# A change to a kernel

A Trainium2 kernel in raw Bass. Each change is traced through the code before it is run; then its result is given, and at the end why.

## The inputs

From the reference program:

~~~python
kernel_name = 'mk_seq_postln_d1_jaxref_r8_4b2c8f'
~~~

The reference program's inputs, by name, type and shape:

~~~text
L0_attn_hidden: float32 [4, 1024, 128]
L0_attn_norm1_w: float32 [128]
L0_attn_norm2_w: float32 [128]
L0_attn_g_wq: float32 [128, 128]
L0_attn_g_kv_down: float32 [128, 32]
L0_attn_g_k_up: float32 [32, 32]
L0_attn_g_v_up: float32 [32, 32]
L0_attn_g_wo: float32 [128, 128]
L0_attn_l_wq: float32 [128, 128]
L0_attn_l_wk: float32 [128, 32]
L0_attn_l_wv: float32 [128, 32]
L0_attn_l_wo: float32 [128, 128]
L0_ffn_sg_w: float32 [256, 128]
L0_ffn_su_w: float32 [256, 128]
L0_ffn_sd_w: float32 [128, 256]
L0_ffn_router_w: float32 [8, 128]
L0_ffn_routing_bias: float32 [8]
L0_ffn_wg: float32 [8, 256, 128]
L0_ffn_wu: float32 [8, 256, 128]
L0_ffn_wd: float32 [8, 128, 256]
~~~

## The kernel

This version passes the check below. Parts that the changes do not touch are left out, as marked.

~~~python
from contextlib import ExitStack
import concourse.bass as bass
from concourse import mybir
F32 = mybir.dt.float32
U32 = mybir.dt.uint32
F16 = mybir.dt.float16
ALU = mybir.AluOpType
ACT = mybir.ActivationFunctionType
AX = mybir.AxisListType
P = 128
D = 128
HEADS, GROUPS, HD = 16, 4, 8
REP = HEADS // GROUPS
B, S = 4, 1024
TPB = S // P
TILES = B * TPB
WINDOW = 32
CT = 4
# ... lines 19 to 23 left out
VW = 32
EXPERTS, FF = 8, 256
UNITS = (1 + EXPERTS) * FF // P
WEIGHTS = 2 * FF + FF // P * D
EXPERT_LOADS, GLOBAL_LOADS, LOCAL_LOADS = 5, 5, 5
RMS_EPS, LN_EPS = 1e-6, 1e-5
BANK = 512
def nth(steps, name):
    return steps.index(name) + 1
LAYERS = 2
SLOT_COLS = 2 * BANK
RING_SLOTS, PROB_SLOTS = 2, 6
SIDES = 2
LAG, SHUT_LAG, BAND_LAG, MASK_AT = 2, 4, 4, 2
KEYS = 32
BLOCKS_OF_KEYS = S // KEYS
GAIN = 2.0 ** 11
PARTS = 2
QUARTERS = PARTS * PARTS
TURNED = REP + 1
TURNS = 3
LOCAL_STEPS = 2
LAST_LOCALS = 4
# ... lines 47 to 53 stand in the diff
SHARE_CHUNKS = (4, 2, 2)
SHARE_TILES = tuple(CT * n for n in SHARE_CHUNKS)
TILES_SO_FAR = tuple(sum(SHARE_TILES[:n + 1]) for n in range(SHARES))
SHARE_FIRST = (0,) + TILES_SO_FAR[:-1]
POSITIONS = 2 * TILES + EXPERTS
SHARE_ENDS = tuple(2 * tiles - EXPERTS for tiles in TILES_SO_FAR[:-1]) + (POSITIONS,)
SHARE_BEGINS = (0,) + SHARE_ENDS[:-1]
SHARE_POSITIONS = tuple(end - begin for begin, end in zip(SHARE_BEGINS, SHARE_ENDS))
READY_POSITIONS = tuple(SHARE_BEGINS[FINAL] + EXPERTS * (part + 1) for part in range(FINAL)) + (POSITIONS,)
CAPACITY = TILES
X_BLOCKS = EXPERTS * CAPACITY + EXPERTS
LISTS = tuple(EXPERTS * (part + 1) for part in range(SHARES))
LATE = CHUNKS - 2
TO_ROW, FIRST_EXPERT, GAIN_AT, WEIGHT = range(D, D + 4)
ROW = D + 4
SCAN, ENDS = 8, 16
SHIFTS = tuple(tuple(2 ** n for n in range(6) if 2 ** n < tiles) for tiles in SHARE_TILES)
END_SHIFTS = tuple(tuple(2 ** n for n in range(6) if 2 ** n < entries) for entries in LISTS)
ROUTE = [(0, "route_add"), (1, "route_stats"), (2, "route_moments"), (4, "route_power"), (8, "route_token"), (10, "route_turn"), (12, "route_move"), (14, "route_logits"), (15, "route_bias")]
CHOOSE = [(17, "choose_exp"), (18, "choose", "prob"), (19, "choose", "first"), (20, "choose", "second"),
          (21, "choose", "third"), (22, "choose", "weights"), (23, "choose_rank"), (24, "choose", "totals"), (25, "choose", "scan"),
          (26, "choose", "slots"), (27, "choose", "slot1"), (28, "choose", "slot2"), (29, "choose", "blocks"),
          (30, "choose", "ends"), (31, "choose", "starts"), (32, "choose", "past"), (33, "choose", "rows"),
# ... lines 77 to 79 left out
INSIDE = [CHOOSE + SEND,
          CHOOSE[:1] + [(17, "choose", "prob"), (17, "choose", "first"), (20, "choose", "second"), (20, "choose", "third"),
                        (26, "choose", "weights"), (28, "choose_rank"), (34, "choose", "totals"), (34, "choose", "scan"),
                        (35, "choose", "slots"), (35, "choose", "slot1"), (36, "choose", "slot2")]
          + [(46 + i, "send", i) for i in range(SENT_INSIDE)]]
ROUTE_AT = {0: 172, 1: 188, 2: 210, 3: 0, 4: 0, 5: 0}
P_DVE = [["one_plus", "prob", "top1", "is1", "place1", "first1", "mark", "pick1", "others",
         "top2", "is2", "place2", "first2", "pick2", "picks", "total", "inverse", "weight2", "gain", "weight1",
         "totals", "earlier", *(f"scan{n}" for n in SHIFTS[part]), "slot", "slot_start", "base", "chosen1", "slot1",
         "chosen2", "slot2", "index1", "index2", "over", *(["avail"] if part else []),
         *(["early_left", "early_more", "early_first", "second_from"] if part else ["fresh"]),
         *(["mid_left", "mid_first", "third_from"] if part == FINAL else []), *(["rest"] if part else []),
         *(["early_over", "early"] if part < FINAL else []),
         *(f"ends{n}" for n in END_SHIFTS[part]), "start", "gap", "jump", "past", "leap", "block", "place", "row",
         "owners", "expert", "weights_at", "table", *(["clipped", "newly"] if part < FINAL else []),
         *(["taken_first", "taken_rest"] if 0 < part < FINAL else [])] for part in range(SHARES)]
LOCAL_OFFSETS = {3: [2], 4: [2], 5: [2, 6], 6: [2, 6], 7: [2, 6]}
LOCAL_INSIDE = {(b, qt): offsets for b in range(1, B) for qt, offsets in LOCAL_OFFSETS.items()} | {(B - 1, TPB - 1): [2, 6, 10, 14]}
PAUSES = {(1, 3, CT): 38}
CHUNK_ORDER = [(0, 0, 0), (0, 0, 1), (0, 1, 0), (0, 1, 1), (1, 0, 0), (0, 2, 0), (1, 0, 1), (0, 2, 1),
               (1, 1, 0), (0, 3, 0), (1, 1, 1), (0, 3, 1), (1, 2, 0), (1, 2, 1), (1, 3, 0), (1, 3, 1)]
PREPARE = [(0, "square"), (2, "sum"), (3, "invert"), (4, "refine"), (5, "scale"), (8, "turn_tokens"),
           (9, "move_tokens"), (11, "project", 0), (12, "rotate", 0), (14, "project", 1), (15, "rotate", 1),
           (16, "add"), (17, "turn_values"), (18, "move_values"), (18, "square_heads"), (20, "sum_heads"),
           (21, "invert_heads"), (22, "normalise"), (23, "split_heads"), (25, "pair_parts"),
           (28, "turn_parts", 2), (29, "move_parts", 2), (31, "turn_parts", 0), (32, "move_parts", 0),
           (32, "spread_keys"), (34, "turn_parts", 1), (35, "move_parts", 1)]
PREPARE_STEPS, PREPARE_VALUES = 36, 18
SIDE_MOVES = {"turn_tokens": "move_tokens", "project": "rotate", "turn_values": "move_values", "turn_parts": "move_parts",
              "route_turn": "route_move", "route_logits": "route_bias", "choose_rank": "choose"}
SPACING = 14
FIRST_STARTS = (-37, -16)
CLEAR_VALUES_AT, CLEAR_BLOCKS_AT = {-33: 1, -32: 2}, {-31: 0, -15: 1}
ONES_AT, BLOCK_ONES_AT = {-20: 1, -18: 2}, {-6: 0, -4: 1}
BAND_AT, REPEAT_BAND_AT = -36, -31
ROUTE_CONSTANTS_AT, ROUTE_MADE = 20, 11
CONSTANT_NAMES = ("rank", "numbers", "regions", "first_slots", "origins", "origins_twice", "origins_thrice", "multiples")
CONSTANT_SIZES = (EXPERTS, max(SHARE_POSITIONS), EXPERTS, EXPERTS, EXPERTS + 1, 2 * EXPERTS + 1, 3 * EXPERTS + 1, EXPERTS * (CAPACITY + 1))
CONSTANTS = sum(CONSTANT_SIZES)
CLEAR_ROWS_EVERY, ROWS_CLEARED = 8, EXPERTS + 1
BAND_STEPS = 17
FILLED = {0: (1, 0), 1: (1, 1), 3: (2, 0)}
FILL_PAIRS = [c * CT // 2 + pair for c in FILLED for pair in range(CT // 2)]
FILLS = len(FILL_PAIRS)
FILL_BUFFERS = 4
FILL = [(6, "fill_gate", 0), (7, "fill_gated", 0), (12, "fill_hidden", 0), (15, "fill_gate", 1), (16, "fill_gated", 1),
        (18, "fill_gate", 2), (19, "fill_gate", 3), (19, "fill_hidden", 1), (20, "fill_down", 0), (21, "fill_down", 1),
        (22, "fill_gated", 2), (23, "fill_gated", 3), (23, "fill_moved", 0), (23, "fill_moved", 1), (24, "fill_gate", 4),
        (25, "fill_gated", 4), (26, "fill_hidden", 2), (27, "fill_hidden", 3), (32, "fill_gate", 5), (33, "fill_gated", 5),
        (33, "fill_hidden", 4), (34, "fill_hidden", 5), (36, "fill_added", 0), (37, "fill_added", 1)]
FILL_END = [(1, "fill_down", 2), (1, "fill_down", 3), (1, "fill_moved", 2), (1, "fill_moved", 3), (2, "fill_down", 4),
            (2, "fill_down", 5), (2, "fill_moved", 4), (2, "fill_moved", 5), (8, "fill_added", 2), (8, "fill_added", 3),
            (8, "fill_added", 4), (8, "fill_added", 5)]
class Steps:
    def __init__(self, engine, steps, semaphore, value):
        self.engine, self.steps, self.semaphore, self.value = engine, steps, semaphore, value
    def __call__(self, name, instruction, *operands):
        before = self.value(nth(self.steps, name) - 1)
# ... lines 138 to 142 left out
def choice_tiles(sb):
# ... lines 144 to 146 left out
    v["logits"] = [sb(f"route_logits{part}", [P, SHARE_TILES[part], EXPERTS]) for part in range(SHARES)]
# ... lines 148 to 155 left out
def choose(dve, st, v, part, p_dve, ranked, stage):
    step = Steps(dve, P_DVE[part], p_dve, lambda n: n)
    tiles, positions, begin, entries = SHARE_TILES[part], SHARE_POSITIONS[part], SHARE_BEGINS[part], LISTS[part]
# ... lines 159 to 169 left out
    of_stage = slice(begin, begin + positions)
# ... lines 171 to 180 left out
    if stage == "prob":
# ... lines 182 to 184 left out
    if stage == "first":
# ... lines 186 to 191 left out
    if stage == "second":
# ... lines 193 to 196 left out
    if stage == "third":
# ... lines 198 to 200 left out
    if stage == "totals":
        step("totals", dve.tensor_copy, scan[0][:, SCAN:SCAN + tiles, :], ranked[1])
        step("earlier", dve.tensor_copy, slot, ranked[0])
    if stage == "scan":
# ... lines 205 to 207 left out
    if stage == "slots":
# ... lines 209 to 211 left out
    if stage == "slot1":
# ... lines 213 to 216 left out
    if stage == "slot2":
        step("index1", dve.tensor_copy, index[:, of_part, 0], slot1)
        step("index2", dve.tensor_copy, index[:, of_part, 1], slot2)
    if stage == "blocks":
# ... lines 221 to 242 left out
    if stage == "ends":
# ... lines 244 to 246 left out
    if stage == "starts":
# ... lines 248 to 251 left out
    if stage == "past":
# ... lines 253 to 256 left out
    if stage == "rows":
# ... lines 258 to 260 left out
    if stage == "experts":
# ... lines 262 to 269 left out
            if part:
                for n, name in enumerate(("taken_first", "taken_rest")):
                    step(name, dve.tensor_tensor, taken[:, 0:EXPERTS], taken[:, 0:EXPERTS],
                         newly[:, n * EXPERTS:(n + 1) * EXPERTS], ALU.add)
    if stage == "weights":
        step("total", dve.tensor_tensor, total, top1, top2, ALU.add)
        step("inverse", dve.reciprocal, total, total)
        step("weight2", dve.tensor_tensor, marked[:, of_part, WEIGHT], top2, total, ALU.mult)
        step("gain", dve.tensor_tensor, top1, top1, top2, ALU.subtract)
        step("weight1", dve.tensor_tensor, marked[:, of_part, GAIN_AT], top1, total, ALU.mult)
def slot_order():
    order, step, local = [], 0, iter((1, b, qt) for b in range(B) for qt in range(TPB))
    banks, lodging = {}, {}
    def add_local(bank, host=None):
        nonlocal step
        tile = next(local)
        step += PAUSES.get(tile, 0)
        order.append((tile, None, None, step))
        if host is None:
            banks[tile] = bank
        else:
            lodging[tile] = host
    for j, (b, qt) in enumerate((b, qt) for b in range(B) for qt in range(TPB)):
        start, inside = step, list(LOCAL_INSIDE.get((b, qt), []))
# ... lines 294 to 300 stand in the diff
                order.append(((0, b, qt), kt, pair, step))
                step += 1
    left = B * TPB - sum(len(v) for v in LOCAL_INSIDE.values())
    for i in range(left):
        add_local(SIDES + i - (left - SIDES) if i >= left - SIDES else (j + 1 + i) % 2)
        step += 1 if i >= left - LAST_LOCALS else LOCAL_STEPS
    assert next(local, None) is None
    return order, banks, lodging
def attention_layers(nc, st):
    x, ident, ident_half, band, select = (st[k] for k in ("x", "ident", "ident_half", "band", "select"))
    order, banks, lodging = slot_order()
    chunk_number = {chunk: k for k, chunk in enumerate(CHUNK_ORDER)}
    ROUTED = [(2, n * CT // TPB, n % (TPB // CT)) for n in range(LATE)]
    chunk_number.update({chunk: k for k, chunk in enumerate(ROUTED)})
    local_number = {chunk: k for k, chunk in enumerate(c for c in CHUNK_ORDER if c[0] == 1)}
    weighed_in = []
    for n, (tile, kt, pair, step) in enumerate(order):
        if kt is None:
            weighed_in.append((step + BAND_LAG, 0, n, tile, kt))
        elif pair:
            diagonal = kt == tile[2]
            weighed_in.append((step + (SHUT_LAG if diagonal else LAG), diagonal, n - 1, tile, kt))
    weighed_in.sort()
    first_step, last_step, tile_last = {}, {}, {}
    for when, _, _, tile, _ in weighed_in:
        host = lodging.get(tile, tile)
        first_step.setdefault(host, when)
        last_step[host] = tile_last[tile] = when
    hosts = list(last_step)
    hosts.sort(key=last_step.get)
    USES = len(hosts)
    members = [[host] + [tile for tile in lodging if lodging[tile] == host] for host in hosts]
    position = {tile: u for u in range(USES) for tile in members[u]}
    place_of = {tile: k for u in range(USES) for k, tile in enumerate(members[u])}
    members_so_far = [sum(len(members[v]) for v in range(u + 1)) for u in range(USES)]
    adds_so_far = [sum(1 + (len(members[v]) > 1) for v in range(u + 1)) for u in range(USES)]
    bank_of = [banks[host] for host in hosts]
    first_weighed = {u: first_step[host] for u, host in enumerate(hosts)}
    last_weighed = {u: last_step[host] for u, host in enumerate(hosts)}
    slots = [(tile, kt, pair) for tile, kt, pair, _ in order]
    slot_step = [step for _, _, _, step in order]
    weighings = [(tile, kt, n) for _, _, n, tile, kt in weighed_in]
    weigh_at, firsts, lasts, tile_weighed = {}, {}, {}, {}
    for w, (when, _, _, tile, _) in enumerate(weighed_in):
        weigh_at.setdefault(when, []).append(w)
        firsts.setdefault(position[tile], w)
        lasts[position[tile]] = w
        tile_weighed[tile] = w + 1
    for u in range(USES):
        assert weighings[firsts[u]][0] == hosts[u]
    N = len(slots)
    score_at = {s: n for n, s in enumerate(slot_step)}
    shut_at = {s + MASK_AT: n for n, s in enumerate(slot_step) if slots[n][1] == slots[n][0][2]}
    banded_at = {s + MASK_AT: n for n, s in enumerate(slot_step) if slots[n][1] is None}
    shut_number = {n: k for k, n in enumerate(shut_at.values())}
    banded_number = {n: k for k, n in enumerate(banded_at.values())}
    weighing_of = {}
    for w, (tile, kt, n) in enumerate(weighings):
        weighing_of[n] = w
        if kt is not None:
            weighing_of[n + 1] = w
    ot_at, ot_last, ot_free = [], [None] * TURNED_TILES, []
    for u in range(USES):
        at = ot_at[-1] + len(members[u - 1]) if u else 0
        at = at if at + len(members[u]) <= TURNED_TILES else 0
        held = [ot_last[k] for k in range(at, at + len(members[u])) if ot_last[k] is not None]
        ot_at.append(at)
        ot_free.append(max(held) + 1 if held else 0)
# ... lines 369 to 375 stand in the diff
    for u in sorted(range(USES), key=first_weighed.get):
        before[u] = next((v for v in sorted(range(USES), key=first_weighed.get, reverse=True)
                          if bank_of[v] == bank_of[u] and first_weighed[v] < first_weighed[u]), None)
        assert before[u] is None or added_step[before[u]] <= first_weighed[u], (hosts[u], hosts[before[u]])
        assert not ot_free[u] or added_step[ot_free[u] - 1] <= last_weighed[u]
    chosen_after = {sum(SHARE_CHUNKS[:part + 1]) - 1: part for part in range(FINAL)}
    part_of_chunk = [part for part in range(SHARES) for _ in range(SHARE_CHUNKS[part])]
    def stages_beside(starts, route_starts=()):
        beside = {}
        for k, start in enumerate(route_starts):
            for when, *stage in ROUTE + (INSIDE[chosen_after[k]] if k in chosen_after else []):
                beside.setdefault(start + when, []).append((ROUTED[k], *stage))
        for chunk, start in zip(CHUNK_ORDER, starts):
            for when, *stage in PREPARE:
                if stage[0] in ("turn_values", "move_values", "spread_keys") and not chunk[0]:
                    continue
                beside.setdefault(start + when, []).append((chunk, *stage))
        return beside
    def banks_of(starts, route_starts=()):
        bank_for, free_from, beside = {}, [min(starts)] * SIDES, stages_beside(starts, route_starts)
        start_of = dict(zip(CHUNK_ORDER, starts)) | dict(zip(ROUTED, route_starts))
        moved_at = [{tuple(stage): when for when, *stage in PREPARE + ROUTE + (INSIDE[chosen_after[k]] if k in chosen_after else [])}
                    for k in range(LATE)]
        for s in sorted(beside):
            for chunk, *stage in beside[s]:
                if stage[0] not in SIDE_MOVES:
                    continue
                bank = free_from.index(min(free_from))
                if free_from[bank] > s:
                    return None
                k = chunk_number[chunk] if chunk[0] == 2 else 0
                moved = (SIDE_MOVES[stage[0]], *(("totals",) if stage[0] == "choose_rank" else stage[1:]))
                free_from[bank] = start_of[chunk] + moved_at[k][moved] + 1
                bank_for[chunk, *stage] = bank
        return bank_for
    starts = list(FIRST_STARTS)
    for layer, b, c in CHUNK_ORDER[len(starts):]:
        ready = added_step[position[0, b, c * CT + CT - 1]] + 1 if layer else 0
        if layer and b >= 2:
            ready = max(ready, tile_last[1, b - 2, TPB - 1] + 1 - PREPARE_VALUES)
        start = max(starts[-1] + SPACING, ready)
        while banks_of(starts + [start]) is None:
            start += 1
        starts.append(start)
    for chunk, start in zip(CHUNK_ORDER, starts):
        needed = min(slot_step[n] for n, (tile, _, _) in enumerate(slots) if tile[:2] == chunk[:2] and tile[2] // CT == chunk[2])
        assert start + PREPARE_STEPS <= needed, (chunk, start, needed)
    route_starts = []
    for k, (_, b, c) in enumerate(ROUTED):
        start = max(ROUTE_AT[k], added_step[position[1, b, c * CT + CT - 1]] + 1)
        while banks_of(starts, route_starts + [start]) is None:
            start += 1
        route_starts.append(start)
    beside, bank_for = stages_beside(starts, route_starts), banks_of(starts, route_starts)
    fills = {}
    for first, entries in ((starts[-1], FILL), (slot_step[N - LAST_LOCALS], FILL_END)):
        for when, *stage in entries:
            fills.setdefault(first + when, []).append(stage)
    STEPS_ALL = range(min(beside), max(max(beside), max(fills), added_step[-1]) + 1)
    ROPE = ["cosine", "sine_even", "sine_odd", "values"]
    NORM = ["head_sum", "head_mean", "head_square", "head_product", "head_factor", "head_scale", "normed"]
    SUM, SPLITS, PAIRINGS = 6, PARTS, 3
    with ExitStack() as ctx:
        def sb(name, shape, dt=F32):
            return ctx.enter_context(nc.sbuf_tensor(name, shape, dt))
        def ps(name, shape, dt=F32):
            return ctx.enter_context(nc.psum_tensor(name, shape, dt))
        def sem(name):
            return ctx.enter_context(nc.semaphore(name))
        def two(name, shape, dt=F32):
            return [sb(f"{name}{p}", shape, dt) for p in range(2)]
        qs, ks, kd, va, vd = (st[k] for k in ("qs", "ks", "kd", "va", "vd"))
        prob = sb("prob", [P, PROB_SLOTS * SLOT_COLS])
        sums = sb("sums", [P, REP, P // VW, VW])
        rden = sb("rden", [P, REP * P // VW, 1 + LODGERS])
        on = sb("on", [P, 1 + LODGERS, P // VW, REP, HD])
        ot = sb("ot", [P, TURNED_TILES, P])
        ps_s = ps("ps_s", [P, RING_SLOTS * SLOT_COLS])
        ps_v = [ps(f"ps_v{p}", [P, REP, P]) for p in range(2)]
        ps_p = [ps(f"ps_p{p}", [P, BANK]) for p in range(SIDES)]
        def sums_bank(u):
            return ps_v[bank_of[u]][:] if bank_of[u] < 2 else ps_p[bank_of[u] - 2][:].rearrange("p (r q) -> p r q", r=REP)
        def values_of(tile, kb):
            _, b, _ = tile
            first = kb * P + LODGE - place_of[tile] * LODGED
            return st["vd_all"][b % 2][:, first:first + P]
        def scores_at(n, at_col, width):
            first = n % RING_SLOTS * SLOT_COLS + at_col
# ... lines 464 to 467 left out
        def key_blocks(qt):
            blocks = [(4 * qt, 0, 2 * KEYS, 4 * KEYS), (4 * qt + 2, 2 * KEYS, 2 * KEYS, BANK + 8 * KEYS),
                      (4 * qt + 1, KEYS, 2 * KEYS, BANK), (4 * qt + 3, 3 * KEYS, KEYS, 12 * KEYS)]
            return blocks + ([(4 * qt - 1, 0, KEYS, 0)] if qt else [])
        def side_tokens(chunk):
            return ps_p[bank_for[chunk, "turn_tokens"]][:]
        def side_projected(chunk, h):
            return ps_p[bank_for[chunk, "project", h]][:].rearrange("p (t d) -> p t d", t=2)
        def side_values(chunk):
            return ps_p[bank_for[chunk, "turn_values"]][:].rearrange("p (b t d) -> p b t d", b=4, t=CT)
        def side_parts(chunk, j):
            return ps_p[bank_for[chunk, "turn_parts", j]][:].bitcast(F16).rearrange("p (r n) -> p r n", n=2 * P)
# ... lines 480 to 496 left out
        scored, exped, shut, banded, weighed = (sem(n) for n in ("scored", "exped", "shut", "banded", "weighed"))
# ... lines 498 to 511 left out
        R_STEPS = (["sum"] + [f"stats{t}" for t in range(CT)] + [f"moments{t}" for t in range(CT)]
# ... lines 513 to 516 left out
        def after(engine, semaphore, value):
            if value > 0:
                engine.wait_ge(semaphore, value)
# ... lines 520 to 527 left out
        def side_route(chunk):
            return ps_p[bank_for[chunk, "route_turn"]][:]
# ... lines 530 to 534 left out
        def fill_scores(n):
            return ps_s[:, n % RING_SLOTS * SLOT_COLS:(n % RING_SLOTS + 1) * SLOT_COLS]
# ... lines 537 to 545 left out
        def side_logits(chunk):
            return ps_p[bank_for[chunk, "route_logits"]][:, 0:CT * EXPERTS].rearrange("p (t e) -> p t e", e=EXPERTS)
        def side_ranks(chunk):
            tiles = SHARE_TILES[part_of_chunk[chunk_number[chunk]]]
            return ps_p[bank_for[chunk, "choose_rank"]][:, 0:2 * tiles * EXPERTS].rearrange(
                "p (k t e) -> p k t e", k=2, e=EXPERTS)
        def batch_weighed(layer, b):
            return max(tile_weighed[layer, b, qt] for qt in range(TPB))
        def batch_scored(b):
            return max(n for n, (tile, _, _) in enumerate(slots) if tile[1] == b) + 1
# ... lines 556 to 560 left out
        def at_every_step(attend, stages):
            for s in STEPS_ALL:
                attend(s)
                for chunk, name, *where in beside.get(s, []):
                    if name in stages:
                        stages[name](chunk, chunk_number[chunk], *where)
                for name, n in fills.get(s, []):
# ... lines 568 to 571 left out
        def _(sp):
# ... lines 573 to 586 left out
            for k, chunk in enumerate(ROUTED):
                after(sp, r_dve, route_value(k - 1, "sum"))
# ... lines 589 to 591 left out
        def _(pool):
            newest, sent = [], [0] * FINAL
            def issued(semaphore, value):
                newest[:] = [(semaphore, value)]
            def square(chunk, k):
                layer, b, c = chunk
                if layer:
                    pool.wait_ge(added, adds_so_far[position[0, b, c * CT + CT - 1]])
# ... lines 600 to 603 left out
                after(pool, xt_turned, k)
# ... lines 605 to 612 left out
            def add(chunk, k):
                pool.wait_ge(rope, rope_value(k, 1, "sine_odd"))
                after(pool, norm, norm_value(k - 1, "normed"))
                pool.tensor_tensor(roped[:], roped[:], tsin[:], ALU.add).then_inc(roped_ready, 1)
                issued(roped_ready, k + 1)
            def square_heads(chunk, k):
                pool.wait_ge(roped_ready, k + 1)
                after(pool, split, SPLITS * k)
# ... lines 621 to 630 left out
            def spread_keys(chunk, k):
# ... lines 632 to 635 left out
                pool.wait_ge(*newest[0])
                for part in range(FINAL):
                    after(pool, st["dispatched"][part], sent[part])
# ... lines 639 to 672 left out
            def set_block_ones(p):
                pool.wait_ge(blocks_zeroed, 3 * (p + 1))
                pool.wait_ge(*newest[0])
# ... lines 676 to 679 left out
            def shut_later(n):
                pool.wait_ge(exped, n + 1)
# ... lines 682 to 716 left out
            def fill_hidden(n):
                pool.wait_ge(fill_silus, n + 1)
                pool.wait_ge(fill_ups, n + 1)
                after(pool, fill_downs, n - FILL_BUFFERS + 1)
# ... lines 721 to 750 left out
        def _(act):
            def invert(chunk, k):
                act.wait_ge(summed, SUM * k + 2)
                after(act, xn_ready, k)
# ... lines 755 to 765 left out
            def attend(s):
# ... lines 767 to 773 left out
                if s not in score_at:
                    return
                n = score_at[s]
# ... lines 777 to 779 left out
                act.activation(probs_at(n, 0, SLOT_COLS), scores_at(n, 0, SLOT_COLS), ACT.Exp,
                               scale=HD ** -0.5 / GAIN ** 2).then_inc(exped, 1)
            def route_move(chunk, k):
# ... lines 783 to 785 left out
                else:
                    after(act, r_logits, k)
# ... lines 788 to 792 left out
            def fill_gated(n):
# ... lines 794 to 796 left out
                after(act, fill_hiddens, n - FILL_BUFFERS + 1)
# ... lines 798 to 800 left out
            def fill_moved(n):
                act.wait_ge(fill_downs, n + 1)
                if not n:
                    act.wait_ge(weighed, weighing_of[N - LAST_LOCALS - 1] + 1)
# ... lines 805 to 809 left out
        def _(dve):
# ... lines 811 to 827 left out
            def move_tokens(chunk, k):
# ... lines 829 to 833 left out
                after(dve, projected, 2 * k)
                dve.tensor_scalar(xt[:], side_tokens(chunk), st["norm_w"][chunk[0]][:], None, ALU.mult
                                  ).then_inc(xt_ready, 1)
            def rotate(chunk, k, h):
# ... lines 838 to 841 left out
                after(dve, norm, norm_value(k - 1, "normed"))
# ... lines 843 to 857 left out
                if layer:
                    after(dve, values_turned, local_number[chunk])
# ... lines 860 to 891 left out
            def split_heads(chunk, k):
                dve.wait_ge(norm, norm_value(k, "normed"))
                after(dve, turned, TURNS * k)
# ... lines 895 to 898 left out
            def move_parts(chunk, k, j):
# ... lines 900 to 903 left out
                if j == TURNS - 1:
                    if layer:
                        after(dve, keys_out, GROUPS * local_number[chunk])
# ... lines 907 to 917 left out
            def heads_of(u):
                count = len(members[u])
# ... lines 920 to 923 left out
                after(dve, heads_turned, u)
# ... lines 925 to 929 left out
                after(dve, y_ready, ot_free[u])
                dve.transpose(ot[:, ot_at[u]:ot_at[u] + count, :].rearrange("p k q -> p (k q)"),
                              on[:, 0:count].rearrange("p k b r d -> p (k b r d)")).then_inc(heads_turned, 1)
            def add_tokens(u):
                dve.wait_ge(y_ready, u + 1)
                count = len(members[u])
                for first, end in [(0, 1), (1, count)][:1 + (count > 1)]:
                    _, b, qt = members[u][first]
                    of = x[:, b * TPB + qt:b * TPB + qt + end - first, :]
                    dve.tensor_tensor(of, of, sums_bank(u)[:, first:end, :], ALU.add).then_inc(added, 1)
            def band_of(n):
                if not banded_number[n]:
                    dve.wait_ge(band_made, BAND_STEPS)
                dve.wait_ge(exped, n + 1)
                dve.tensor_tensor(probs_at(n, 0, SLOT_COLS), probs_at(n, 0, SLOT_COLS), band[:], ALU.mult
                                  ).then_inc(banded, 1)
            sums_at = {last_weighed[u]: u for u in range(USES)}
            assert len(sums_at) == USES
            def attend(s):
                if s in banded_at:
                    band_of(banded_at[s])
                if s in project_at:
                    add_tokens(project_at[s])
# ... lines 953 to 957 left out
            def route_add(chunk, k):
                _, b, c = chunk
                dve.wait_ge(added, adds_so_far[position[1, b, c * CT + CT - 1]])
                dve.wait_ge(r_loaded, 16 * (k + 1))
                of = x[:, tiles_of(chunk), :]
                route_step(k)("sum", dve.tensor_tensor, of, of, r_in[:], ALU.add)
# ... lines 964 to 984 left out
            def choose_stage(chunk, k, stage):
                part = chosen_after[k]
                if stage == "prob":
                    dve.wait_ge(p_exped[part], 1)
                if stage == "totals":
                    dve.wait_ge(p_ranked[part], 1)
                    dve.wait_ge(route_made, ROUTE_MADE)
                ranked = [side_ranks(chunk)[:, n] for n in range(2)] if stage == "totals" else None
                choose(dve, st, choice, part, p_dve[part], ranked, stage)
            at_every_step(attend, {"sum": sum_squares, "refine": refine_tokens, "move_tokens": move_tokens,
# ... lines 995 to 999 left out
        def _(pe):
# ... lines 1001 to 1005 left out
            def turn_tokens(chunk, k):
                pe.wait_ge(xn_ready, k + 1)
                take_side(bank_for[chunk, "turn_tokens"], xt_ready, k + 1)
# ... lines 1009 to 1011 left out
            def project_tokens(chunk, k, h):
# ... lines 1013 to 1017 left out
                take_side(bank_for[chunk, "project", h], rope, rope_value(k, h, "values"))
# ... lines 1019 to 1023 left out
            def turn_values(chunk, k):
# ... lines 1025 to 1027 left out
                take_side(bank_for[chunk, "turn_values"], values_out, GROUPS * (local_number[chunk] + 1))
# ... lines 1029 to 1032 left out
            def turn_parts(chunk, k, j):
                pe.wait_ge(paired, PAIRINGS * (k + 1))
                take_side(bank_for[chunk, "turn_parts", j], parts_out, turn_value(k, j))
# ... lines 1036 to 1041 left out
                        for r in range(REP):
                            last = pe.transpose(side_parts(chunk, j)[:, r, t * P:(t + 1) * P],
                                                pairs[:, 2 * j + t, r].rearrange("p g i d -> p (g i d)"), ident_half[:])
                last.then_inc(turned, 1)
            def route_turn(chunk, k):
                pe.wait_ge(r_dve, route_value(k, TOKEN))
                take_side(bank_for[chunk, "route_turn"], r_moved, k + 1)
                for t in range(CT):
                    last = pe.transpose(side_route(chunk)[:, t * P:(t + 1) * P], x[:, tiles_of(chunk).start + t, :], ident[:])
                last.then_inc(r_turned, 1)
            def route_logits(chunk, k):
                pe.wait_ge(r_moved, k + 1)
                if not k:
                    pe.wait_ge(st["experts_loaded"], 16 * EXPERT_LOADS)
                take_side(bank_for[chunk, "route_logits"], r_dve, route_value(k, "logit"))
                for t in range(CT):
                    last = pe.matmul(side_logits(chunk)[:, t, :], routed_tokens(k)[:, t, :], st["w_router"][:], start=True, stop=True)
                last.then_inc(r_logits, 1)
            def choose_rank(chunk, k):
                pe.wait_ge(route_made, ROUTE_MADE)
                part = chosen_after[k]
                picks = choice["picks"][:, 0:SHARE_TILES[part], :]
                pe.wait_ge(p_dve[part], picked(part, "picks"))
                take_side(bank_for[chunk, "choose_rank"], p_dve[part], picked(part, "earlier"))
                pe.matmul(side_ranks(chunk)[:, 0], st["earlier"][:], picks, start=True, stop=True)
                pe.matmul(side_ranks(chunk)[:, 1], st["ones"][:], picks, start=True, stop=True).then_inc(p_ranked[part], 1)
            def score(n):
                tile, kt, pair = slots[n]
                layer, b, qt = tile
                if qt % CT == 0 and (kt == qt and pair == 0 or kt is None):
                    chunk = (layer, b, qt // CT)
                    pe.wait_ge(parts_out, TURNS * (chunk_number[chunk] + 1))
                    if layer:
                        pe.wait_ge(keys_out, GROUPS * (local_number[chunk] + 1))
                after(pe, exped, n - RING_SLOTS + 1)
                if n == N - LAST_LOCALS:
                    pe.wait_ge(fill_ups, FILLS)
                if layer:
                    blocks = key_blocks(qt)
                    for m, (kb, at_query, width, at_col) in enumerate(blocks):
                        first = qt * P + at_query
                        last = pe.matmul(scores_at(n, at_col, REP * width).rearrange("p (r q) -> p r q", r=REP),
                                         kd[b % 2][:, kb, :], qs[b % QUERY_BATCHES][:, :, first:first + width], start=True,
                                         stop=True)
                    last.then_inc(scored, 1)
                    return
                for j in range(2):
                    g = 2 * pair + j
                    rows = slice(g * KEYS, (g + 1) * KEYS)
                    last = pe.matmul(scores_at(n, j * BANK, BANK).rearrange("p (r q) -> p r q", r=REP),
                                     ks[b % QUERY_BATCHES][rows, kt * P:(kt + 1) * P], qs[b % QUERY_BATCHES][rows, :, qt * P:(qt + 1) * P],
                                     start=True, stop=True)
                last.then_inc(scored, 1)
            def weigh(w):
                tile, kt, n = weighings[w]
                layer, b, qt = tile
                u = position[tile]
                bank = sums_bank(u)
                if layer:
                    pe.wait_ge(banded, banded_number[n] + 1)
                elif kt == qt:
                    pe.wait_ge(shut, shut_number[n + 1] + 1)
                else:
                    pe.wait_ge(exped, n + 2)
                if qt % CT == 0 and (kt == qt or layer):
                    chunk = (layer, b, qt // CT)
# ... lines 1108 to 1111 left out
                if u == USES - LAST_LOCALS:
# ... lines 1113 to 1115 left out
                elif w == firsts[u] and before[u] is not None:
                    pe.wait_ge(added, adds_so_far[before[u]])
                if layer:
                    blocks = key_blocks(qt)
# ... lines 1120 to 1129 left out
                last.then_inc(weighed, 1)
            def project_heads(u):
                pe.wait_ge(heads_turned, u + 1)
                for k, (layer, _, _) in enumerate(members[u]):
                    last = pe.matmul(sums_bank(u)[:, k, :], ot[:, ot_at[u] + k, :], st["wo"][layer][:], start=True, stop=True)
                last.then_inc(y_ready, 1)
            def fill_gate(n):
                if not n:
                    pe.wait_ge(exped, N - LAST_LOCALS)
                after(pe, fill_ups, n - RING_SLOTS + 1)
                for f in range(2 * FF // P):
                    last = pe.matmul(fill_scores(n)[:, f * 2 * P:(f + 1) * 2 * P], weights[:, f * P:(f + 1) * P], fill_tokens(n),
                                     start=True, stop=True)
                last.then_inc(fill_gates, 1)
            def fill_down(n):
                pe.wait_ge(fill_hiddens, n + 1)
                if not n:
                    pe.wait_ge(added, adds_so_far[USES - LAST_LOCALS - 1])
                after(pe, fill_moves, n - 1)
                hidden = fill_hidden_to[n % FILL_BUFFERS].rearrange("p (f t n) -> p f t n", f=2, t=2)
                for t in range(2):
                    for f in range(2):
                        at_col = 2 * FF + f * D
                        last = pe.matmul(fill_sums(n)[:, t, :], hidden[:, f, t, :], weights[:, at_col:at_col + D], start=f == 0,
                                         stop=f == 1)
                last.then_inc(fill_downs, 1)
            def attend(s):
                if s in score_at:
                    score(score_at[s])
                if s in project_at:
                    project_heads(project_at[s])
                for w in weigh_at.get(s, []):
                    weigh(w)
            at_every_step(attend, {"turn_tokens": turn_tokens, "project": project_tokens, "turn_values": turn_values,
                                   "turn_parts": turn_parts, "route_turn": route_turn, "route_logits": route_logits,
                                   "choose_rank": choose_rank, "fill_gate": fill_gate, "fill_down": fill_down})
PAIRS = POSITIONS // 2
SHARE_PAIRS = tuple(end // 2 for end in SHARE_ENDS)
READY_PAIRS = tuple(end // 2 for end in READY_POSITIONS)
RING = 8
GROUP = 4
SHARED_FIRST = [8, 9, 10, 11]
SHARED_LAST = [12, 13, 14, 15, 4, 5]
SEQUENCE = ([("shared", j) for j in SHARED_FIRST] + [("routed", m) for m in range(PAIRS)] + [("shared", j) for j in SHARED_LAST])
ROUTED_AT = {m: n for n, (kind, m) in enumerate(SEQUENCE) if kind == "routed"}
SHARED_AT = {j: n for n, (kind, j) in enumerate(SEQUENCE) if kind == "shared"}
MARKED_AT = {ROUTED_AT[m] + 2: m // GROUP for m in range(0, PAIRS, GROUP)}
LATE_BEGIN, LATE_AT = 1, 4
PICK_AT = {1: {"blocks": 4, "ends": 4, "starts": 5, "past": 5, "rows": 6, "experts": 6},
           2: {"prob": 8, "first": 8, "second": 9, "third": 9, "weights": 9, "totals": 11, "scan": 11, "slots": 11, "slot1": 12,
               "slot2": 12, "blocks": 13, "ends": 14, "starts": 15, "past": 16, "rows": 17, "experts": 18}}
TURN_AT = {c: SHARED_AT[c * CT // 2] - 3 if c * CT // 2 in SHARED_LAST else SHARED_FIRST.index(c * CT // 2) // 2 - 1
           for c in range(LATE) if c not in FILLED} | {c: LATE_AT + c - LATE for c in range(LATE, CHUNKS)}
LOGITS_AT = LATE_AT + 2
GATHERED_AT = {0: 34, 1: 36, 3: 38, 4: 40, 2: 41, 5: 42, 6: 46, 7: 47}
LAST = 2
IN_TIME = [f for f, when in GATHERED_AT.items() if f not in FILLED and when <= SHARED_AT[2 * f] + LAST]
END_AT = {f: SHARED_AT[2 * f + 1] + LAST if f in IN_TIME else when + 1 for f, when in GATHERED_AT.items()}
# ... lines 1188 to 1192 left out
def expert_phase(nc, ins, out, st):
# ... lines 1194 to 1200 left out
    LATE_STEPS = (["sum"] + [f"stats{t}" for t in range(LATE_TILES)] + [f"moments{t}" for t in range(LATE_TILES)]
                  + ["var_eps", "shift", "logit"])
    with ExitStack() as ctx:
# ... lines 1204 to 1247 left out
        results = sorted(END_AT, key=END_AT.get)
        powers = results
        def after(engine, semaphore, value):
            if value > 0:
                engine.wait_ge(semaphore, value)
        def part_of(m):
            return sum(m >= end for end in SHARE_PAIRS)
        def group_of(m):
            return sum(m >= end for end in READY_PAIRS)
# ... lines 1257 to 1260 left out
        def routed_before(n):
            return sum(kind == "routed" for kind, _ in SEQUENCE[:max(n, 0)])
# ... lines 1263 to 1266 left out
        def beside(n):
            return n > ROUTED_AT[PAIRS - 1] and n % 2 == 1
        def y_of(n):
            return ps_h[:].rearrange("p f t n -> p (f t n)")[:, 0:2 * D].rearrange("p (t d) -> p t d", d=D) if beside(n) else ps_y[:]
        def y_before(n):
            return max([k for k in range(n) if beside(k) == beside(n)], default=-1)
        def turned_at(step):
            return [c for c, when in TURN_AT.items() if when == step]
        TURNED = sorted(TURN_AT, key=TURN_AT.get)
        block = ctx.enter_context(nc.Block())
        @block.sync
        def _(sp):
# ... lines 1279 to 1287 left out
            for m in range(PAIRS):
                if m % GROUP == 0:
                    after(sp, p_dve[part_of(m)], picked(part_of(m), "row"))
# ... lines 1291 to 1294 left out
                after(sp, rows_turned, m - RING + 1)
                after(sp, marks_read, len(MARKS) * ((m - RING) // GROUP + 1))
# ... lines 1297 to 1343 left out
        def _(act):
            def silu(n):
                act.wait_ge(gates, n + 1)
                after(act, hiddens, n - 1)
                act.activation(gated[n % 2][:], gate(n), ACT.Silu).then_inc(silus, 1)
            def move_rows(m):
                act.wait_ge(rows_turned, m + 1)
                after(act, gates, ROUTED_AT[m] - 1)
# ... lines 1352 to 1355 left out
            def move_hidden(n):
                act.wait_ge(h_turned, SEQUENCE[n][1] + 1)
                after(act, downs, n - 1)
# ... lines 1359 to 1364 left out
            def normed(f):
                place = results.index(f)
                act.wait_ge(f_dve[f], nth(END, "shift"))
                after(act, out_stored[place % RESULTS], 16 * (place // RESULTS))
# ... lines 1369 to 1378 left out
            for step in STEPS:
# ... lines 1380 to 1392 left out
                for f in [f for f, when in END_AT.items() if when + END_STEPS[f] == step]:
# ... lines 1394 to 1396 left out
        def _(dve):
# ... lines 1398 to 1407 left out
            def multiply(n):
                dve.wait_ge(silus, n + 1)
                if routed(n):
                    after(dve, h_turned, routed_before(n - 1))
                    to = hidden[n % 2][:]
                else:
                    after(dve, downs, n - 1)
# ... lines 1415 to 1456 left out
            for n in STEPS:
# ... lines 1458 to 1463 left out
                if n == LATE_BEGIN:
                    dve.wait_ge(x_loaded, 16)
                    late_step()("sum", dve.tensor_tensor, x[:, late, :], x[:, late, :], x_in[:], ALU.add)
# ... lines 1467 to 1479 left out
                for part, stage in [(part, stage) for part, at in PICK_AT.items() for stage, when in at.items() if when == n]:
                    if stage == "prob":
                        dve.wait_ge(p_exped[part], 1)
                    if stage == "totals":
                        dve.wait_ge(p_ranked[part], 1)
                    choose(dve, st, choice, part, p_dve[part], [ps_r[:, 1 + k] for k in range(2)], stage)
                for f in [f for f, when in GATHERED_AT.items() if when == n]:
                    combine(f, n)
                for f in [f for f, when in END_AT.items() if when == n]:
# ... lines 1489 to 1492 left out
                for f in [f for f, when in END_AT.items() if when + END_STEPS[f] - 1 == n]:
# ... lines 1494 to 1497 left out
        def _(pe):
# ... lines 1499 to 1510 left out
            def gate_up(n):
# ... lines 1512 to 1516 left out
                after(pe, hiddens, n - 1)
# ... lines 1518 to 1526 left out
            def turn_hidden(n):
                pe.wait_ge(hiddens, n + 1)
                after(pe, h_moved, SEQUENCE[n][1])
# ... lines 1530 to 1540 left out
            def turn_tokens(c):
# ... lines 1542 to 1546 left out
            def down(n):
# ... lines 1548 to 1552 left out
                after(pe, y_out, y_before(n) + 1)
                if beside(n):
# ... lines 1555 to 1563 left out
            for c in turned_at(-1):
                turn_tokens(c)
            for n in STEPS:
# ... lines 1567 to 1574 left out
                for part in [part for part, at in PICK_AT.items() if at.get("weights", -2) + 1 == n]:
# ... lines 1576 to 1585 left out
                for c in turned_at(n):
                    if c >= LATE:
                        pe.wait_ge(l_tokens, CT * (c - LATE + 1))
                    turn_tokens(c)
# ... lines 1590 to 1644 left out
def program(nc, ins, out):
    with ExitStack() as ctx:
# ... lines 1647 to 1676 left out
        for name, size in names.items():
# ... lines 1678 to 1698 left out
def kernel(**inputs):
# ... lines 1700 to 1702 left out
    a = {k.replace("L0_attn_", "").replace("L0_ffn_", ""): np.asarray(v) for k, v in inputs.items()}
# ... lines 1704 to 1729 left out
    arrays = {f"in_{k}": np.ascontiguousarray(v) for k, v in arrays.items()}
    nc = bacc.Bacc("TRN2", target_bir_lowering=False, num_devices=1)
    ins = {k[3:]: nc.dram_tensor(k, v.shape, mybir.dt.from_np(v.dtype), kind="ExternalInput").ap()
           for k, v in arrays.items()}
# ... lines 1734 to 1736 left out
~~~

## The check

Each version is built for the chip and then run in the instruction-level simulator with its race detector on. The run must end, and the outputs must be finite and agree with the reference within bounds. A version can fail by a data race, a semaphore race, a deadlock, NaN or inf, wrong values, a read of memory that it has not written, or a refusal by the build. The simulator fills memory that was never written with NaN and refuses most reads of bytes that still belong to an earlier tile. The race detector takes semaphore waits and drains, with what follows from them, as order. Queue order serves between TensorE's matmuls and transposes, except in the row-tile case below; on another engine it does not order a compute instruction's write after an earlier compute instruction's read, whatever the distance. It also counts as data races, when nothing orders them, two engines on one PSUM bank and 32-partition quadrant, reads included; two matmuls from different row tiles of one tiling mode into one bank and quadrant; and two Pool instructions in which different Q7 cores both read or both write the same 16 partitions, the cores being counted from each operand's start partition. A wait on an engine's compute instruction covers its earlier compute instructions. Most reads of SBUF or PSUM bytes last written under another tensor's name are refused, padding included.

## Change 1, to the kernel above

~~~diff
--- before.py
+++ after.py
@@ -47,7 +47,7 @@
 LODGERS, LODGED = 2, HD + 1
 TURNED_TILES = LODGERS + 2
 LODGE = (LODGERS * LODGED + KEYS - 1) // KEYS * KEYS
-POST, LAST_POST = 3, 2
+POST, LODGERS_POST, LAST_POST = 3, 5, 2
 VALUE_BATCHES, QUERY_BATCHES = 3, 3
 SHARES = 3
 FINAL = SHARES - 1
@@ -294,7 +294,7 @@
         banks[0, b, qt] = j % 2
         for kt in [qt] + list(range(qt)):
             if inside and step - start >= inside[0]:
-                add_local((j + 1) % 2, (0, b, qt) if len(inside) <= LODGERS else None)
+                add_local((j + 1) % 2, (0, b, qt) if len(LOCAL_INSIDE[b, qt]) <= LODGERS else None)
                 inside.pop(0)
                 step += 1
             for pair in range(2):
@@ -369,7 +369,7 @@
         ot_last[at:at + len(members[u])] = [u] * len(members[u])
     project_at, added_step = {}, []
     for u in range(USES):
-        begin = max(last_weighed[u] + (LAST_POST if u >= USES - LAST_LOCALS else POST), added_step[-1] + 1 if u else 0)
+        begin = max(last_weighed[u] + (LAST_POST if u >= USES - LAST_LOCALS else LODGERS_POST if len(members[u]) > 1 else POST), added_step[-1] + 1 if u else 0)
         project_at[begin] = u
         added_step.append(begin)
     before = {}
~~~

### Trace

1. The diff. Hunk 1 adds `LODGERS_POST = 5`. Hunk 2 makes the lodging test read `len(LOCAL_INSIDE[b, qt])` instead of the shrinking `inside`; this touches `banks`, `lodging`, and so `members`, `USES`, `place_of`. Hunk 3 gives a use with several members `begin = last_weighed + 5`; this touches `project_at`, `added_step`, and what follows from them (the asserts on `before` and the `ot` ring, `starts`, `route_starts`).

2. Which tiles change with hunk 2? Lists of one or two offsets give the same answer as before. Only (3,7), with `[2, 6, 10, 14]`, differs: locals three and four, previously lodged, now get bank `(31+1)%2 = 0`. `USES` grows by two. The slot steps are untouched, as the `add_local` calls and step increments are the same.

3. Steps of the slots. Batch 0 takes 72 steps, batches 1 and 2 take 80; in a batch after batch 0 the tiles start at +0, 2, 6, 12, 21, 32, 46, 62. So (3,7) starts at s0 = 232+62 = 294. Its locals stand at s0+2, 7, 10, 15 and are weighed 4 later: 6, 11, 14, 19. The host's last weighing is at 19+2 = 21.

4. Does bank 0 come free in time? (3,6), bank 0, three members, is last weighed at s0+1, so begin is s0+6. Local a: first weighed 6, and 6 <= 6 holds. Then a adds at 9, b (weighed 11) at 14, c (weighed 14) meets 14 <= 14, adds at 17, d (weighed 19) at 22. (3,7) itself adds at 24. The first two leftover locals are weighed at 24 (bank 0, after d) and 26 (bank 1, after (3,7) at 24). The asserts hold.

5. Can the two equalities deadlock? In PE `attend`, `project_heads` precedes `weigh`. At s0+14 PE issues b's projection, then waits for b's `added` before weighing c. DVE runs `add_tokens` on `y_ready` at that step; c's `band_of` stood at step 12, and b's heads were due at its last weighing, step 11. At s0+6 the same order serves. No cycle forms.

6. Do the batch boundaries survive the later begin? (b,7) ends at next start+1 and begins at +6. (b+1,0) is last weighed at 5, begins at 8; (b+1,1) shares bank 1 and is weighed at 7: 6 <= 7.

7. The `ot` ring has 4 places. Three members sit at 0..2, (b+1,0) at 3, (b+1,1) wraps to 0, held by (b,7): added 6 <= 7. At the end (3,6) holds 0..2, a 3, b 0 (6 <= 11), c 1, d 2, (3,7) 3 (a at 9 <= 21). These fit. The `last_weighed` values 1, 6, 11, 14, 19, 21, 24, 26 are distinct, so `len(sums_at) == USES` stands.

8. Do layer-1 chunks still meet `start + PREPARE_STEPS <= needed`? (1,1,1): (0,1,7) last 153, added 158, start 159, 195 against local 12 at 200. (1,2,0): max(187,180) = 187, 223 against 246. (1,2,1): added 238, start 239, 275 against 280. (1,3,0): (0,3,3) last 254, added 259, start 260, 296 against 304. (1,3,1): (0,3,7) added 318, start 319, 355 against 356. This last would fail with a begin of +5, but (3,7) now has one member and keeps `POST`; that is the tie between hunks 2 and 3.

9. Could `banks_of` push a start beyond that slack? The overlapping groups (159, 173, 187) and (239, 260) were (157, 171, 185) and (237, 258): the same relative offsets, hence the same bank result. 319 stands after 296 alone.

10. Route starts: readiness 205 for k=2 is below 210; k=3 becomes 239, k=4 285, k=5 309. The loop raises a start until banks fit, and `route_add` waits with `adds_so_far` of the same position. Lodged columns: c and d now have `place_of` 0, which `values_of` handles as any host. Part of `weigh` is left out.

11. Semaphore values of `added`, `y_ready` and `heads_turned` all come from the same `members` list, so increments and thresholds move together. The riskiest place is c's weighing in bank 0 at the step of b's add; `pe.wait_ge(added, adds_so_far[before[u]])` closes it against both overwrite and collision. The forecast is a pass.

Verdict before the run: it passes the check (chance of passing: 88 in 100).

### Result

The version deadlocked.

~~~text
DeadlockException: Deadlock detected!
simulate(): machine quiescent with 12 timeline(s) still parked — deadlock:
  Core 0: DVE waits for an instruction of its own.
  Core 0: DVE is stuck at I-3089 (TensorTensor, kernel.py:140): r_dve (Sem164) is 29 and must be >= 30. DVE I-3089 (TensorTensor, kernel.py:140) would add 1, but DVE is stuck at it; 60 more instructions would add to it.
  Core 0: PE is stuck at I-5840 (EventSemaphore, just before kernel.py:1038): paired (Sem156) is 36 and must be >= 39. PL I-515 (TensorCopy, kernel.py:626) would add 1, but PL is stuck at it; 11 more instructions would add to it.
  Core 0: SP is stuck at I-141 (DMACopy, kernel.py:589): r_dve (Sem164) is 29 and must be >= 31. DVE I-3089 (TensorTensor, kernel.py:140) would add 1, but DVE is stuck at it; 60 more instructions would add to it.
  Core 0: PL is stuck at I-515 (TensorCopy, kernel.py:626): split (Sem155) is 24 
~~~

## Trying a fix

DVE I-3089 needs r_dve 30 and finds 29. SP's 31 is likely chunk 2's "sum", with 15 values a chunk, so `route_add` of chunk 2 precedes chunk 1's last step, likely "logit" in `route_bias`. PE and PL are blocked behind it. `LODGERS_POST` moves the preparations at 157, 171 and 185 to 159, 173 and 187. Both side banks are then full at 187, 188, 201, 202, 204 and 205, so `banks_of` lifts routes 0 and 1 from 177 and 194 to 179 and 196. Chunk 1's bias falls at 211, while `ROUTE_AT[2]` still starts chunk 2 at 210. The start loop checks banks, never this order. It must supply a lower bound from the previous route; raising only `ROUTE_AT[2]` would leave the bound missing for the other chunks.

~~~diff
--- before.py
+++ after.py
@@ -423,5 +423,6 @@
     route_starts = []
     for k, (_, b, c) in enumerate(ROUTED):
-        start = max(ROUTE_AT[k], added_step[position[1, b, c * CT + CT - 1]] + 1)
+        start = max(ROUTE_AT[k], added_step[position[1, b, c * CT + CT - 1]] + 1,
+                    route_starts[-1] + ROUTE[-1][0] + 1 if route_starts else 0)
         while banks_of(starts, route_starts + [start]) is None:
             start += 1
~~~

Chunk 2 now starts at 196 + 16 = 212, after the bias at 211. Its side intervals, 222 to 224 and 226 to 227, meet at most one other user. Routes 0 to 2 then keep their earlier distances from the moved preparations. Chunks 3, 4 and 5 stay at 239, 285 and 309, already far enough apart. What remains is a fault hidden in left-out sending, weighing or filling code. Chance of passing: 88 in 100.

The patched version passed the check.

The passing run bears out the order fault; the patched version was not run on a chip. The 15 values a chunk and the "logit" step rest on left-out lines, as the cause says. The patch cures it and keeps all three hunks. It gives up chunk 2's start at 210. A start at 211 would also keep the order, since `stages_beside` lists chunk 1 first within a step.

## Why change 1 failed

The rule is in the code: `Steps` takes `before` from the step that precedes it in the list, and the message shows the instruction of kernel.py:140, inside `Steps`, waiting for such a count; the wait itself is on a left-out line. So a step may not be issued ahead of an earlier-counted one on the same engine. The Trainium skill's PSUM page calls VectorE's queue strict FIFO, so a chip would hang too; not run. Before the change chunk 1's bias fell at 194 + 15 = 209, one step before 210. Only that spacing protected the order.

The trace in hindsight. Step 10 fell short. Its "The loop raises a start until banks fit" is true but was not followed up. It looked only at readiness for k=2 to 5, did not compute the route starts that `banks_of` yields, and did not ask whether chunk k+1's `route_add` could precede chunk k's `route_bias`.

Step 9's "the same relative offsets, hence the same bank result" holds among the `PREPARE` chunks only. Against the fixed `ROUTE_AT` values 188 and 210 the offsets moved by two steps.

`ROUTE`, `ROUTE_AT`, `PREPARE`, `SIDE_MOVES`, `banks_of` and step 8's own start 187, with the 173 that `SPACING` gives before it, were enough to find the starts 196 and 210. Step 5 closed "No cycle forms" for attention alone. Step 11 counted `added`, `y_ready` and `heads_turned`, but not `r_dve`. Its "The riskiest place is c's weighing in bank 0" was false, and so was its forecast of a pass.

To carry over. When a change shifts some start times in a static schedule and others are fixed constants, recompute every start that a shared-bank search can push. Then check that instructions counted by one in-order semaphore are still issued in counting order on their engine.
